# Retrieval cross-attention, causal self-attention and routed attention experts

A Trainium2 kernel in raw Bass, and a series of changes to it. Each change is traced through the code, then its result is given.

The kernel runs three attention stages over four 128-row tiles on one core, with one instruction stream per engine and hand-placed semaphores. First, queries are matched against a long context, the best rows are gathered by GpSimd into `mem`, and a shared-key attention runs on them; a causal self-attention follows, then a router and a loop over attention experts weighted by gates. TensorE forms keys, values, scores and outputs in PSUM banks; Scalar copies and exponentiates, Vector masks, reduces and builds `kblk` and `vblk`, and GpSimd scales the probabilities in `E`. Many buffers have two halves chosen by the tile's parity, and each step waits for a count that grows by a fixed amount per tile. The sync queue issues the loads and reloads expert weights into two slots.

## The inputs

The reference program's inputs, by name, type and shape:

~~~text
x: float32 [8, 64, 256]
ctx_1024: float32 [8, 1024, 256]
L0_xattn_Wq: float32 [256, 256]
L0_xattn_Wkv: float32 [32, 256]
L0_xattn_Wc: float32 [256, 256]
L0_attn_wq: float32 [1024, 256]
L0_attn_wk: float32 [1024, 256]
L0_attn_wv: float32 [1024, 256]
L0_attn_wo: float32 [256, 1024]
L0_ffn_rW1: float32 [128, 256]
L0_ffn_rb1: float32 [128]
L0_ffn_ln_g: float32 [128]
L0_ffn_ln_b: float32 [128]
L0_ffn_rW2: float32 [8, 128]
L0_ffn_rb2: float32 [8]
L0_ffn_qW: float32 [8, 256, 256]
L0_ffn_qb: float32 [8, 256]
L0_ffn_kW: float32 [8, 256, 256]
L0_ffn_kb: float32 [8, 256]
L0_ffn_vW: float32 [8, 256, 256]
L0_ffn_vb: float32 [8, 256]
L0_ffn_oW: float32 [8, 256, 256]
L0_ffn_ob: float32 [8, 256]
~~~

## The kernel

This version passes the check below. Parts that the changes do not touch are left out, as marked.

~~~python
from contextlib import ExitStack
import concourse.bass as bass
from concourse import mybir
F32 = mybir.dt.float32
U32 = mybir.dt.uint32
ALU = mybir.AluOpType
ACT = mybir.ActivationFunctionType
AX = mybir.AxisListType
P = 128
EPS = 1e-5
NORM_GROUPS = [(0, 1, 2, 3), (0, 1), (2, 3), (0, 1), (2, 3), (0, 1, 2, 3)]
class Tile:
    def __init__(self, c, i=None, first=0):
        self.c, self.i = c, i
        self.n = first + c if i is None else 8 * i + (first + c)
        self.two = c % 2
        self.t = c % 4
        self.weights = (c // 4) % 2
        self.expert = c // 4 if i is None else 2 * i + c // 4
    def count(self, per_tile, extra=0):
        return self.n * per_tile + extra
def wait(eng, sem, value):
    if isinstance(value, int) and value <= 0:
        return
    eng.wait_ge(sem, value)
def row_of(dram, e):
    return dram[e] if isinstance(e, int) else dram[bass.ds(e, 1)].squeeze(0)
def build(nc, A):
    x_d, out_d = A["x"], A["out"]
    NT, D, H = 4, 256, 16
    B, L, M = A["ctxT"].shape[0], 64, A["ctxT"].shape[3]
    NE = A["w_qkv"].shape[0]
    C = D // P
    HP = H // 2
    CORE0 = NT
    LAST = NT * NE
    ctx = ExitStack()
    with ctx:
        def sb(name, shape, dt=F32):
            return ctx.enter_context(nc.sbuf_tensor(name, shape, dt))
        def sem(name):
            return ctx.enter_context(nc.semaphore(name))
        bank = [ctx.enter_context(nc.psum_tensor(f"bank{i}", [P, 512], F32)) for i in range(6)]
        match_banks = ctx.enter_context(nc.psum_tensor("bank67", [P, 1024], F32))
# ... lines 45 to 100 left out
        def w_of(which, par):
            return wqkv[:, par, which * C * D:(which + 1) * C * D].rearrange("p (c n) -> p c n", c=C)
        qkT = sb("qkT", [P, 2, 2 * C, P])
        kblk = sb("kblk", [P, 2, C, 2, 8, L])
        vblk = sb("vblk", [P, 2, 2, HP, 32])
        E = sb("E", [P, 2, H, L])
        PT = sb("PT", [P, 2, HP, P])
        OT = sb("OT", [P, NT, C, P])
# ... lines 109 to 113 left out
        ld = {name: sem(f"ld_{name}") for name in (
            "const", "x", "w1", "router", "w2q", "w2k", "w2v", "w2o", "ob")}
        ld_ctx = [sem(f"ld_ctx{b}") for b in range(B)]
        ld_mem = [sem(f"ld_mem{t}") for t in range(NT)]
        ld_wqkv = [sem(f"ld_wqkv{p}") for p in range(2)]
        ld_wo = [sem(f"ld_wo{p}") for p in range(2)]
# ... lines 120 to 129 left out
        memT_made, memT_copied = sem("memT_made"), sem("memT_copied")
        kv1_made, k1_copied, v1_copied = sem("kv1_made"), sem("k1_copied"), sem("v1_copied")
        qk_made, qk_copied = sem("qk_made"), sem("qk_copied")
        kblk_ready = sem("kblk_ready")
        v_made, v_copied = sem("v_made"), sem("v_copied")
        s_made = sem("s_made")
        max_done = sem("max_done")
        sub_done = sem("sub_done")
        exp_done = sem("exp_done")
        sum_done = sem("sum_done")
        recip_done, r_ready = sem("recip_done"), sem("r_ready")
        p_ready = sem("p_ready")
        pT_made, pT_copied = sem("pT_made"), sem("pT_copied")
        o_made, o_copied = sem("o_made"), sem("o_copied")
        y_made = sem("y_made")
        p2_made, p2_act, p2_dve = sem("p2_made"), sem("p2_act"), sem("p2_dve")
        s2_made, s2_masked, s2_max, s2_sub, s2_exp, s2_sum, s2_recip, s2_p = (
            sem(f"s2_{n}") for n in ("made", "masked", "max", "sub", "exp", "sum", "recip", "p"))
        pT2_made, pT2_copied = sem("pT2_made"), sem("pT2_copied")
        o2_made, o2_act, o2_dve = sem("o2_made"), sem("o2_act"), sem("o2_dve")
        y2_made = sem("y2_made")
        h_made, hT_made, hT_copied, l_made = sem("h_made"), sem("hT_made"), sem("hT_copied"), sem("l_made")
        r_chain, r_exp_in, r_exp = sem("r_chain"), sem("r_exp_in"), sem("r_exp")
        h_ready, hid_normed = sem("h_ready"), sem("hid_normed")
        gates_ready, gT_made, gT_copied = sem("gates_ready"), sem("gT_made"), sem("gT_copied")
        y_all = sem("y_all")
        final_ready = sem("final_ready")
        block = ctx.enter_context(nc.Block())
        @block.sync
        def _(sp):
            sp.dma_start(xres[:, :, :], x_d.rearrange("(t p) d -> p t d", p=P)).then_inc(ld["x"], 16)
            sp.dma_start(const[:, :], A["const"]).then_inc(ld["const"], 16)
            sp.dma_start(row_base[:, :], A["row_base"]).then_inc(ld["const"], 16)
            sp.dma_start(w1q[:, :, :], A["w1q"]).then_inc(ld["w1"], 16)
            for b in range(B):
                sp.dma_start(ctxT[:, b], A["ctxT"][b]).then_inc(ld_ctx[b], 16)
                if b == 0:
                    sp.dma_start(w1kv[:, :, :], A["w1kv"]).then_inc(ld["w1"], 16)
                    sp.dma_start(w1c[:, :, :], A["w1c"]).then_inc(ld["w1"], 16)
            for name, dst in (("w2q", w2q), ("w2k", w2k), ("w2v", w2v), ("w2o", w2o)):
                sp.dma_start(dst[:, :, :], A[name]).then_inc(ld[name], 16)
            sp.dma_start(rw1[:, :, :], A["rw1"]).then_inc(ld["router"], 16)
            sp.dma_start(rw2[:, :], A["rw2"]).then_inc(ld["router"], 16)
            for dst, name in ((rb1, "rb1"), (lng, "ln_g"), (lnb, "ln_b"), (rb2, "rb2")):
                sp.dma_start(dst[:, :], A[name].partition_broadcast(P)).then_inc(ld["router"], 16)
            sp.dma_start(ob[:, :], A["ob"]).then_inc(ld["ob"], 16)
            def load_expert(e, par, before):
                wait(sp, qk_made, 4 * before)
                wait(sp, v_made, 4 * before)
                sp.dma_start(wqkv[:, par, :], row_of(A["w_qkv"], e)).then_inc(ld_wqkv[par], 16)
                wait(sp, v_copied, 4 * before)
                sp.dma_start(vb[:, par, :], row_of(A["vb"], e).unsqueeze(0).partition_broadcast(P)).then_inc(ld_vb[par], 16)
                if isinstance(before, int) and before <= 0:
                    pass
                else:
                    sp.wait_ge(y_made, 4 * before + CORE0)
                sp.dma_start(wo[:, par, :, :], row_of(A["w_o"], e)).then_inc(ld_wo[par], 16)
            load_expert(0, 0, 0)
            load_expert(1, 1, 0)
            with sp.Fori(1, NE // 2) as i:
                for par in range(2):
                    load_expert(2 * i + par, par, 2 * i + (par - 1))
            for t in range(NT):
                sp.wait_ge(final_ready, t + 1)
                sp.dma_start(out_d.rearrange("(t p) d -> t p d", p=P)[t], final[:, t, :]).then_inc(stored, 16)
            sp.wait_ge(stored, 16 * NT)
        @block.tensor
        def _(pe):
            mm = nc.tensor.matmul
            def core_scores(T, qT_of, q_ready, q_count):
                pe.wait_ge(kblk_ready, T.count(1, 1))
                if q_ready is not None:
                    pe.wait_ge(q_ready, q_count)
                for c in range(C):
                    wait(pe, sub_done, T.count(2, c - 1))
                    for b in range(2):
                        last = mm(bank[c][64 * b:64 * b + 64, :], qT_of(c, b),
                                  kblk[:, T.two, c, b].rearrange("p h k -> p (h k)"), start=True, stop=True)
                    last.then_inc(s_made, 1)
            def core_transposes(T):
                pe.wait_ge(p_ready, T.count(1, 1))
                for half in range(2):
                    wait(pe, pT_copied, T.count(2, half - 1))
                    for j in range(4):
                        p = 4 * half + j
                        last = nc.tensor.transpose(
                            bank[2 + half][:, j * P:(j + 1) * P],
                            E[:, T.two, 2 * p:2 * p + 2].rearrange("p h k -> p (h k)"), ident)
                    last.then_inc(pT_made, 1)
            def core_heads(T, v_sem, v_count):
                pe.wait_ge(pT_copied, T.count(2, 2))
                pe.wait_ge(v_sem, v_count)
                wait(pe, o_copied, T.count(1))
                for p in range(HP):
                    c, q = p // 4, 32 * (p % 4)
                    for b in range(2):
                        last = mm(bank[4][q:q + 32, c * P + 64 * b:c * P + 64 * b + 64], vblk[:, T.two, b, p, :],
                                  PT[:, T.two, p, 64 * b:64 * b + 64], start=True, stop=True,
                                  tile_position=(0, q))
                last.then_inc(o_made, 1)
            def transpose_xn(first):
                for t in range(NT):
                    pe.wait_ge(ln_done, first + t + 1)
                    for c in range(C):
                        last = nc.tensor.transpose(bank[t][:, c * P:(c + 1) * P], xn[:, t, c * P:(c + 1) * P], ident)
                    last.then_inc(xT_made, 1)
# ... lines 236 to 246 left out
            def match(t):
                wait(pe, match_read, t)
                for b in range(2):
                    pe.wait_ge(ld_ctx[2 * t + b], 16)
                for half in range(M // 512):
                    for b in range(2):
                        for c in range(C):
                            last = mm(bank[6 + half][64 * b:64 * b + 64, :],
                                      q1T[:, c, t * P + 64 * b:t * P + 64 * b + 64],
                                      ctxT[:, 2 * t + b, c, half * 512:(half + 1) * 512],
                                      start=(c == 0), stop=(c == C - 1))
                last.then_inc(match_made, 1)
            def mem_transposes(t):
                pe.wait_ge(ld_mem[t], 16)
                wait(pe, k1_copied, t)
                wait(pe, v1_copied, t)
                for c in range(C):
                    last = nc.tensor.transpose(bank[5][:, c * P:(c + 1) * P], mem[:, t, c * P:(c + 1) * P], ident)
                last.then_inc(memT_made, 1)
            def kv1(t):
                pe.wait_ge(memT_copied, t + 1)
                for c in range(C):
                    mm(bank[5][:, 256:384], w1kr[:, c].rearrange("p h d -> p (h d)"),
                       memT[:, t % 2, c, :], start=(c == 0), stop=(c == C - 1))
                for b in range(2):
                    for h2 in range(2):
                        for c in range(C):
                            last = mm(bank[5][64 * h2:64 * h2 + 64, 384 + 16 * b:400 + 16 * b],
                                      memT[:, t % 2, c, 64 * b:64 * b + 64], w1kv[:, c, 16:32],
                                      start=(c == 0), stop=(c == C - 1))
                last.then_inc(kv1_made, 1)
            def scores1(t):
                core_scores(Tile(t), lambda c, b: q1T[:, c, t * P + 64 * b:t * P + 64 * b + 64], None, 0)
            def heads1(t):
                core_heads(Tile(t), v1_copied, t + 1)
            def y1(t):
                pe.wait_ge(o_copied, t + 1)
                pe.wait_ge(match_read, NT)
                for c in range(C):
                    last = mm(bank[6 + t // 2][:, D * (t % 2):D * (t % 2) + D], OT[:, t, c, :], w1c[:, c, :],
                              start=(c == 0), stop=(c == C - 1))
                last.then_inc(y_made, 1)
# ... lines 289 to 319 left out
            for j, (w, k) in enumerate(outputs):
# ... lines 321 to 323 left out
                if j >= 6:
                    pe.wait_ge(p2_act if j % 2 == 0 else p2_dve, (j - 6) // 2 + 1)
                if w is w2v:
                    wide = w2v[:, :, :].rearrange("p c (h j d) -> p c h j d", h=HP, j=2)
# ... lines 328 to 338 left out
            def scores2(t):
                for half in range(2):
                    wait(pe, s2_masked, 2 * t + half - 1)
                    for j in range(4):
                        for b in range(2):
                            last = mm(bank[half][64 * b:64 * b + 64, j * P:(j + 1) * P],
                                      q2T[:, 4 * half + j, t * P + 64 * b:t * P + 64 * b + 64],
                                      k2blk[:, 4 * half + j, 2 * t + b].rearrange("p j k -> p (j k)"),
                                      start=True, stop=True)
                    last.then_inc(s2_made, 1)
            def transposes2(t):
                pe.wait_ge(s2_p, t + 1)
                for half in range(2):
                    wait(pe, pT2_copied, 2 * t + half - 1)
                    for j in range(4):
                        p = 4 * half + j
                        last = nc.tensor.transpose(bank[2 + half][:, j * P:(j + 1) * P],
                                                   E[:, t % 2, 2 * p:2 * p + 2].rearrange("p h k -> p (h k)"), ident)
                    last.then_inc(pT2_made, 1)
# ... lines 358 to 370 left out
            def y2(t):
                pe.wait_ge(o2_act, 2 * t + 2)
                pe.wait_ge(o2_dve, 2 * t + 2)
                if t == 0:
                    pe.wait_ge(ld["w2o"], 16)
                for p in range(HP):
                    last = mm(bank[6 + t // 2][:, D * (t % 2):D * (t % 2) + D], O2T[:, t % 2, p, :], w2o[:, p, :],
                              start=(p == 0), stop=(p == HP - 1))
                last.then_inc(y2_made, 1)
# ... lines 380 to 400 left out
            def qk(T):
                if T.t == 0:
                    pe.wait_ge(ld_wqkv[T.weights], 16 * (T.c // 8 + 1) if T.i is None else 16 * T.i + 16 * (T.c // 8 + 1))
                wait(pe, qk_copied, T.n - CORE0)
                for j in range(2 * C):
                    w = w_of(j // C, T.weights)
                    for c in range(C):
                        last = mm(bank[5][:, j * P:(j + 1) * P], w[:, c, (j % C) * P:(j % C + 1) * P],
                                  xnT[:, c, T.t * P:(T.t + 1) * P], start=(c == 0), stop=(c == C - 1))
                last.then_inc(qk_made, 1)
            def v(T):
                wait(pe, o_copied, T.n - 1)
                wait(pe, v_copied, T.n - CORE0)
                w = w_of(2, T.weights).rearrange("p c (h j d) -> p c h j d", h=HP, j=2)
                for b in range(2):
                    for h2 in range(2):
                        for c in range(C):
                            last = mm(bank[4][64 * h2:64 * h2 + 64, b * P:(b + 1) * P],
                                      xnT[:, c, T.t * P + 64 * b:T.t * P + 64 * b + 64], w[:, c, :, h2, :],
                                      start=(c == 0), stop=(c == C - 1))
                last.then_inc(v_made, 1)
            def scores3(T):
                core_scores(T, lambda c, b: qkT[:, T.two, c, 64 * b:64 * b + 64], qk_copied, T.n - CORE0 + 1)
            def heads3(T, later_v):
                core_heads(T, v_copied, later_v)
            def y3(T):
                pe.wait_ge(o_copied, T.count(1, 1))
                if T.t == 0:
                    pe.wait_ge(ld_wo[T.weights], 16 * (T.c // 8 + 1) if T.i is None else 16 * T.i + 16 * (T.c // 8 + 1))
                for c in range(C):
                    last = mm(bank[6 + T.t // 2][:, D * (T.t % 2):D * (T.t % 2) + D], OT[:, T.t, c, :],
                              wo[:, T.weights, c, :], start=(T.i is None and T.c in (0, 2) and c == 0), stop=False,
                              skip_group_check=True)
                last.then_inc(y_made, 1)
            def step(k, i=None, bounds=(0, LAST)):
                lo, hi = bounds
                def there(s):
                    return i is not None or lo <= s < hi
                if there(k + 1):
                    qk(Tile(k + 1, i, CORE0))
                if there(k - 1):
                    v(Tile(k - 1, i, CORE0))
                if there(k - 3):
                    y3(Tile(k - 3, i, CORE0))
                if there(k):
                    scores3(Tile(k, i, CORE0))
                if there(k - 1):
                    core_transposes(Tile(k - 1, i, CORE0))
                if there(k - 2):
                    made = Tile(k, i, CORE0).n - CORE0
                    heads3(Tile(k - 2, i, CORE0), min(made, LAST) if i is None else made)
# ... lines 452 to 478 left out
        def _(act):
            def copy(dst, src):
                return nc.scalar.activation(dst, src, ACT.Copy)
            def core_exp(T):
                for c in range(2):
                    act.wait_ge(sub_done, T.count(2, c + 1))
                    part = E[:, T.two, 8 * c:8 * c + 8].rearrange("p h k -> p (h k)")
                    nc.scalar.activation(part, part, ACT.Exp).then_inc(exp_done, 1)
            def core_copy_pT(T):
                wait(act, o_made, T.count(1, -1))
                for half in range(2):
                    act.wait_ge(pT_made, T.count(2, half + 1))
                    copy(PT[:, T.two, 4 * half:4 * half + 4].rearrange("p h q -> p (h q)"),
                         bank[2 + half][:, :]).then_inc(pT_copied, 1)
            def core_copy_o(T):
                wait(act, y_made, T.count(1, -3))
                act.wait_ge(o_made, T.count(1, 1))
                copy(OT[:, T.t].rearrange("p c q -> p (c q)"), bank[4][:, 0:C * P]).then_inc(o_copied, 1)
            def copy_xT(first):
                for t in range(NT):
                    act.wait_ge(xT_made, first + t + 1)
                    copy(xnT[:, :, t * P:(t + 1) * P],
                         bank[t][:, 0:C * P].rearrange("p (c q) -> p c q", c=C)).then_inc(xT_copied, 1)
# ... lines 502 to 505 left out
            def copy_memT(t):
                act.wait_ge(memT_made, t + 1)
                copy(memT[:, t % 2].rearrange("p c q -> p (c q)"), bank[5][:, 0:C * P]).then_inc(memT_copied, 1)
            def copy_k1(t):
                act.wait_ge(kv1_made, t + 1)
                wait(act, kblk_ready, t - 1)
                copy(qkT[:, t % 2, C, :], bank[5][:, 256:384]).then_inc(k1_copied, 1)
            copy_memT(0)
            copy_k1(0)
# ... lines 515 to 533 left out
            for n in range(12):
                j = 2 * n
                act.wait_ge(p2_made, j + 1)
                dst = q2T[:, n, :] if n < HP else v2[:, j - 16].rearrange("p h d -> p (h d)")
                copy(dst, bank[j % 6][:, :]).then_inc(p2_act, 1)
            def exp2(t):
                for half in range(2):
                    act.wait_ge(s2_sub, 2 * t + half + 1)
                    part = E[:, t % 2, 8 * half:8 * half + 8].rearrange("p h k -> p (h k)")
                    nc.scalar.activation(part, part, ACT.Exp).then_inc(s2_exp, 1)
            def copy_pT2(t):
                wait(act, o2_made, 2 * (t - 1))
                for half in range(2):
                    act.wait_ge(pT2_made, 2 * t + half + 1)
                    copy(PT[:, t % 2, 4 * half:4 * half + 4].rearrange("p h q -> p (h q)"),
                         bank[2 + half][:, :]).then_inc(pT2_copied, 1)
            def copy_o2(t):
                wait(act, y2_made, t - 1)
                for half in range(2):
                    act.wait_ge(o2_made, 2 * t + half + 1)
                    copy(O2T[0:64, t % 2, 4 * half:4 * half + 4].rearrange("p h q -> p (h q)"),
                         bank[4][0:64, :]).then_inc(o2_act, 1)
# ... lines 556 to 563 left out
            def copy_qk(T):
                act.wait_ge(qk_made, T.n - CORE0 + 1)
                wait(act, s_made, T.count(2, -2))
                wait(act, kblk_ready, T.count(1, -1))
                for j in range(2 * C):
                    last = nc.scalar.activation(qkT[:, T.two, j, :], bank[5][:, j * P:(j + 1) * P], ACT.Identity,
                                                bias=wqkv[:, T.weights, 3 * C * D + j:3 * C * D + j + 1])
                last.then_inc(qk_copied, 1)
            def step(k, i=None):
                def there(s):
                    return i is not None or 0 <= s < LAST
                if there(k + 1):
                    copy_qk(Tile(k + 1, i, CORE0))
                if there(k - 1):
                    core_copy_pT(Tile(k - 1, i, CORE0))
                if there(k - 2):
                    core_copy_o(Tile(k - 2, i, CORE0))
                if there(k):
                    core_exp(Tile(k, i, CORE0))
            step(-1)
            act.wait_ge(hT_made, 1)
            nc.scalar.activation(hidT[:, :], bank[0][:, :], ACT.Relu).then_inc(hT_copied, 1)
            act.wait_ge(r_exp_in, 1)
            nc.scalar.activation(prob[:, :, :], prob[:, :, :], ACT.Exp).then_inc(r_exp, 1)
            act.wait_ge(gT_made, 1)
            copy(gatesT[:, :], bank[2][0:NE, :]).then_inc(gT_copied, 1)
            for k in range(0, 6):
                step(k)
            with act.Fori(0, 3) as i:
                for k in range(6, 14):
                    step(k, i)
            for k in range(30, LAST + 3):
                step(k)
        @block.gpsimd
        def _(pool):
            nc.gpsimd.memset(vblk[:, :, :, :, :], 0.0).then_inc(vblk_zero, 1)
            def root(group):
                ts = NORM_GROUPS[group]
                sl = slice(ts[0], ts[-1] + 1)
                pool.wait_ge(ln_mom, sum(len(g) for g in NORM_GROUPS[:group + 1]))
                nc.gpsimd.tensor_scalar(rstd[:, sl], moments[:, sl, 1], EPS, None, ALU.add).then_inc(ln_eps, 1)
                pool.wait_ge(ln_eps, group + 1)
                nc.gpsimd.tensor_tensor(rstd[:, sl], rstd[:, sl], minus_half[:, 0:len(ts)], ALU.pow)\
                  .then_inc(ln_rstd, 1)
            def scale(two, r, r_sem, r_count, done):
                pool.wait_ge(r_sem, r_count)
                nc.gpsimd.tensor_tensor(E[:, two], E[:, two], r[:, two, :].unsqueeze(2).to_broadcast([P, H, L]),
                                        ALU.mult).then_inc(done, 1)
            pool.wait_ge(ld["const"], 32)
            root(0)
            pool.wait_ge(ld["w1"], 48)
            nc.gpsimd.tensor_copy(w1kr[:, :, :, :], w1kv[:, :, 0:16].unsqueeze(2).to_broadcast([P, C, 8, 16]))\
              .then_inc(w1kr_ready, 1)
            order = [("g", 0), ("g", 1), ("g", 2), ("s", 0), ("g", 3), ("s", 1), ("s", 2), ("s", 3)]
            for what, t in order:
                if what == "g":
                    pool.wait_ge(rows_ready, t + 1)
                    pool.indirect_dma_start(
                        mem[:, t, :], None, A["ctx"],
                        bass.IndirectOffsetOnAxis(ap=rows[:, t:t + 1], axis=0)).then_inc(ld_mem[t], 16)
                else:
                    scale(t % 2, recip, recip_done, t + 1, p_ready)
            root(1)
            root(2)
            for t in range(NT):
                scale(t % 2, recip, s2_recip, t + 1, s2_p)
            root(3)
            root(4)
            def step(k, i=None):
                def there(s):
                    return i is not None or 0 <= s < LAST
                if there(k):
                    T = Tile(k, i, CORE0)
                    scale(T.two, rgate, r_ready, T.n - CORE0 + 1, p_ready)
            step(-1)
            root(5)
            for k in range(0, 6):
                step(k)
            with pool.Fori(0, 3) as i:
                for k in range(6, 14):
                    step(k, i)
            for k in range(30, LAST + 3):
                step(k)
        @block.vector
        def _(dve):
            ve = nc.vector
            def bc(ap, n):
                return ap.unsqueeze(2).to_broadcast([P, ap.shape[1], n])
            def normalise(group, ts, src, dst, done):
                before = sum(len(g) for g in NORM_GROUPS[:group])
                for j, t in enumerate(ts):
                    ve.bn_stats(stats[:, t], src(t)).then_inc(ln_stat, 1)
                for j, t in enumerate(ts):
                    dve.wait_ge(ln_stat, before + j + 1)
                    ve.bn_aggr(moments[:, t], stats[:, t]).then_inc(ln_mom, 1)
                dve.wait_ge(ln_rstd, group + 1)
                for t in ts:
                    ve.tensor_scalar(dst(t), src(t), moments[:, t, 0:1], rstd[:, t:t + 1],
                                     ALU.subtract, ALU.mult).then_inc(done, 1)
            def core_kblk(T, k_sem, k_count, shared):
                dve.wait_ge(k_sem, k_count)
                wait(dve, s_made, T.count(2, -2))
                if shared:
                    src = qkT[:, T.two, C, :].rearrange("p (b k) -> p b k", b=2).unsqueeze(1).to_broadcast([P, C, 2, L])
                else:
                    src = qkT[:, T.two, C:2 * C].rearrange("p c (b k) -> p c b k", b=2)
                for h in range(8):
                    last = ve.tensor_scalar(kblk[:, T.two, :, :, h, :], src, head_mask[:, h:h + 1], None, ALU.mult)
                last.then_inc(kblk_ready, 1)
            def core_softmax(T):
                for c in range(2):
                    dve.wait_ge(s_made, T.count(2, c + 1))
                    ve.tensor_reduce(mx[:, T.two, 8 * c:8 * c + 8], bank[c][:, :].rearrange("p (h k) -> p h k", h=8),
                                     AX.X, ALU.max).then_inc(max_done, 1)
                wait(dve, pT_made, T.count(2, -2))
                for c in range(2):
                    dve.wait_ge(max_done, T.count(2, c + 1))
                    ve.tensor_tensor(E[:, T.two, 8 * c:8 * c + 8], bank[c][:, :].rearrange("p (h k) -> p h k", h=8),
                                     bc(mx[:, T.two, 8 * c:8 * c + 8], L), ALU.subtract).then_inc(sub_done, 1)
            def core_sum(T, gated):
                wait(dve, p_ready, T.count(1, -1))
                for c in range(2):
                    dve.wait_ge(exp_done, T.count(2, c + 1))
                    ve.tensor_reduce(ssum[:, T.two, 8 * c:8 * c + 8], E[:, T.two, 8 * c:8 * c + 8], AX.X, ALU.add)\
                      .then_inc(sum_done, 1)
                dve.wait_ge(sum_done, T.count(2, 2))
                ve.reciprocal(recip[:, T.two], ssum[:, T.two]).then_inc(recip_done, 1)
                if gated:
                    dve.wait_ge(recip_done, T.count(1, 1))
                    e = T.expert
                    gate = gates[:, T.t, e:e + 1] if isinstance(e, int) else gates[:, T.t, bass.ds(e, 1)]
                    ve.tensor_scalar(rgate[:, T.two], recip[:, T.two], gate, None, ALU.mult).then_inc(r_ready, 1)
            dve.wait_ge(ld["x"], 16)
            normalise(0, NORM_GROUPS[0], lambda t: xres[:, t], lambda t: xn[:, t], ln_done)
            def search(t):
                dve.wait_ge(match_made, t + 1)
                whole = match_banks[:, :]
                ve.max(top8[:, t], whole).then_inc(match_max, 1)
                dve.wait_ge(match_max, t + 1)
                ve.max_index(top8i[:, t], top8[:, t], whole).then_inc(match_read, 1)
                dve.wait_ge(match_read, t + 1)
                ve.tensor_tensor(rows[:, t:t + 1], top8i[:, t, 0:1], row_base[:, t:t + 1], ALU.add)\
                  .then_inc(rows_ready, 1)
            def copy_v1(t):
                dve.wait_ge(k1_copied, t + 1)
                wait(dve, o_made, t - 1)
                for h2 in range(2):
                    r = slice(64 * h2, 64 * h2 + 64)
                    for b in range(2):
                        last = ve.tensor_copy(
                            vblk[r, t % 2, b, :, 16 * h2:16 * h2 + 16],
                            bank[5][r, 384 + 16 * b:400 + 16 * b].unsqueeze(1).to_broadcast([64, HP, 16]))
                last.then_inc(v1_copied, 1)
            def add_y(t, done, count):
                dve.wait_ge(done, count)
                ve.tensor_tensor(xres[:, t], bank[6 + t // 2][:, D * (t % 2):D * (t % 2) + D], xres[:, t], ALU.add)\
                  .then_inc(x_added, 1)
            dve.wait_ge(ld["const"], 32)
            dve.wait_ge(vblk_zero, 1)
            def kv(t):
                core_kblk(Tile(t), k1_copied, t + 1, True)
                copy_v1(t)
            search(0)
            search(1)
            kv(0)
            search(2)
            core_softmax(Tile(0))
            core_sum(Tile(0), False)
            kv(1)
            search(3)
            core_softmax(Tile(1))
            core_sum(Tile(1), False)
            kv(2)
            core_softmax(Tile(2))
            core_sum(Tile(2), False)
            kv(3)
            core_softmax(Tile(3))
            core_sum(Tile(3), False)
            for half in range(2):
                for t in (2 * half, 2 * half + 1):
                    add_y(t, y_made, 2 * half + 2)
                dve.wait_ge(x_added, 2 * half + 2)
                normalise(1 + half, NORM_GROUPS[1 + half], lambda t: xres[:, t], lambda t: xn[:, t], ln_done)
            for n in range(12):
                j = 2 * n + 1
                dve.wait_ge(p2_made, j + 1)
                if n < HP:
                    src = bank[j % 6][:, :].rearrange("p (b k) -> p b k", b=B)
                    for h2 in range(2):
                        last = ve.tensor_scalar(k2blk[:, n, :, h2, :], src, pair_mask[:, h2:h2 + 1], None, ALU.mult)
                else:
                    last = ve.tensor_copy(v2[:, j - 16].rearrange("p h d -> p (h d)"), bank[j % 6][:, :])
                last.then_inc(p2_dve, 1)
            def softmax2(t):
                wait(dve, pT2_made, 2 * (t - 1))
                for half in range(2):
                    hs = slice(8 * half, 8 * half + 8)
                    dve.wait_ge(s2_made, 2 * t + half + 1)
                    ve.tensor_tensor(E[:, t % 2, hs], bank[half][:, :].rearrange("p (h k) -> p h k", h=8),
                                     causal.unsqueeze(1).to_broadcast([P, 8, L]), ALU.add).then_inc(s2_masked, 1)
                for half in range(2):
                    hs = slice(8 * half, 8 * half + 8)
# ... lines 766 to 772 left out
            def sum2(t):
                wait(dve, s2_p, t - 1)
                for half in range(2):
                    hs = slice(8 * half, 8 * half + 8)
                    dve.wait_ge(s2_exp, 2 * t + half + 1)
                    ve.tensor_reduce(ssum[:, t % 2, hs], E[:, t % 2, hs], AX.X, ALU.add).then_inc(s2_sum, 1)
                dve.wait_ge(s2_sum, 2 * t + 2)
                ve.reciprocal(recip[:, t % 2], ssum[:, t % 2]).then_inc(s2_recip, 1)
            def copy_o2(t):
                wait(dve, y2_made, t - 1)
                for half in range(2):
                    dve.wait_ge(o2_made, 2 * t + half + 1)
                    ve.tensor_copy(O2T[64:128, t % 2, 4 * half:4 * half + 4].rearrange("p h q -> p (h q)"),
                                   bank[5][64:128, :]).then_inc(o2_dve, 1)
# ... lines 787 to 801 left out
            def link(ins):
                links[0] += 1
                ins.then_inc(r_chain, 1)
                dve.wait_ge(r_chain, links[0])
            dve.wait_ge(h_made, 1)
            dve.wait_ge(ld["router"], 96)
            h_ps = bank[4][:, :].rearrange("p (t j) -> p t j", t=NT)
            link(ve.tensor_tensor(hid[:, :, :], h_ps, rb1[:, :].unsqueeze(1).to_broadcast([P, NT, P]), ALU.add))
            normalise(5, NORM_GROUPS[5], lambda t: hid[:, t], lambda t: hid[:, t], hid_normed)
            dve.wait_ge(hid_normed, NT)
            link(ve.tensor_tensor(hid[:, :, :], hid[:, :, :], lng[:, :].unsqueeze(1).to_broadcast([P, NT, P]), ALU.mult))
            ve.tensor_tensor(hid[:, :, :], hid[:, :, :], lnb[:, :].unsqueeze(1).to_broadcast([P, NT, P]), ALU.add)\
              .then_inc(h_ready, 1)
            dve.wait_ge(l_made, 1)
            l_ps = bank[1][:, 0:NT * NE].rearrange("p (t e) -> p t e", t=NT)
            link(ve.tensor_tensor(logit[:, :, :], l_ps, rb2[:, :].unsqueeze(1).to_broadcast([P, NT, NE]), ALU.add))
            link(ve.tensor_reduce(rtmp[:, 0, :], logit[:, :, :], AX.X, ALU.max))
            ve.tensor_tensor(prob[:, :, :], logit[:, :, :], bc(rtmp[:, 0, :], NE), ALU.subtract).then_inc(r_exp_in, 1)
            dve.wait_ge(r_exp, 1)
            link(ve.tensor_reduce(rtmp[:, 1, :], prob[:, :, :], AX.X, ALU.add))
            link(ve.reciprocal(rtmp[:, 2, :], rtmp[:, 1, :]))
            link(ve.tensor_tensor(prob[:, :, :], prob[:, :, :], bc(rtmp[:, 2, :], NE), ALU.mult))
            for t in range(NT):
                link(ve.max(ptop[:, t], prob[:, t]))
# ... lines 826 to 828 left out
            for t in range(NT):
                for r in range(2):
                    link(ve.tensor_scalar(pick[:, r, t, :], iota, itopf[:, t, r:r + 1], ptop[:, t, r:r + 1],
                                          ALU.is_equal, ALU.mult))
            link(ve.tensor_tensor(pick[:, 0], pick[:, 0], pick[:, 1], ALU.add))
            link(ve.tensor_reduce(rtmp[:, 3, :], ptop[:, :, 0:2], AX.X, ALU.add))
            link(ve.reciprocal(rtmp[:, 1, :], rtmp[:, 3, :]))
            ve.tensor_tensor(gates[:, :, :], pick[:, 0], bc(rtmp[:, 1, :], NE), ALU.mult).then_inc(gates_ready, 1)
            dve.wait_ge(gates_ready, 1)
            def copy_v(T):
                dve.wait_ge(v_made, T.n - CORE0 + 1)
                wait(dve, o_made, T.count(1, -1))
                if T.t == 0:
                    dve.wait_ge(ld_vb[T.weights], 16 * (T.c // 8 + 1) if T.i is None else 16 * T.i + 16 * (T.c // 8 + 1))
                bias = vb[:, T.weights, :].rearrange("p (h j d) -> p h j d", h=HP, j=2)
                for h2 in range(2):
                    r = slice(64 * h2, 64 * h2 + 64)
                    last = ve.tensor_tensor(
                        vblk[r, T.two, :, :, 16 * h2:16 * h2 + 16],
                        bank[4][r, 0:2 * P].rearrange("p (b h d) -> p b h d", b=2, h=HP),
                        bias[r, :, h2, :].unsqueeze(1).to_broadcast([64, 2, HP, 16]), ALU.add)
                last.then_inc(v_copied, 1)
            def step(k, i=None):
                def there(s):
                    return i is not None or 0 <= s < LAST
                if there(k + 1):
                    T = Tile(k + 1, i, CORE0)
                    core_kblk(T, qk_copied, T.n - CORE0 + 1, False)
                if there(k - 1):
                    copy_v(Tile(k - 1, i, CORE0))
                if there(k):
                    core_softmax(Tile(k, i, CORE0))
                    core_sum(Tile(k, i, CORE0), True)
            for k in range(-1, 6):
                step(k)
            with dve.Fori(0, 3) as i:
                for k in range(6, 14):
                    step(k, i)
            for k in range(30, LAST + 3):
                step(k)
            dve.wait_ge(y_all, 1)
            for t in range(NT):
                ve.tensor_tensor(final[:, t], bank[6 + t // 2][:, D * (t % 2):D * (t % 2) + D], xres[:, t], ALU.add)\
                  .then_inc(final_ready, 1)
def kernel(**inputs):
    import numpy as np
    import concourse.bacc as bacc
    from concourse.bass_utils import run_bass_kernel_spmd
    def halves(w):
        n, k = w.shape
        return np.ascontiguousarray(w.T.reshape(k // P, P, n).transpose(1, 0, 2))
    g = {k: np.asarray(v) for k, v in inputs.items()}
    x, ctx = g["x"], g["ctx_1024"]
# ... lines 882 to 884 left out
    a = {
# ... lines 886 to 890 left out
        "w1c": halves(g["L0_xattn_Wc"]),
        "w2q": halves(g["L0_attn_wq"]),
        "w2k": halves(g["L0_attn_wk"]),
        "w2v": halves(g["L0_attn_wv"]),
        "w2o": halves(g["L0_attn_wo"]),
        "rw1": halves(g["L0_ffn_rW1"]),
        "rw2": np.ascontiguousarray(g["L0_ffn_rW2"].T),
# ... lines 898 to 910 left out
    a["w_o"] = np.ascontiguousarray(np.stack([halves(g["L0_ffn_oW"][e]) for e in range(ne)]))
    row = np.arange(P)[:, None]
    const = np.concatenate([
        np.eye(P),
# ... lines 915 to 920 left out
    a["const"] = np.ascontiguousarray(const)
    a["row_base"] = np.ascontiguousarray(((2 * np.arange(4)[None, :] + row // l) * m).astype(np.uint32))
    nc = bacc.Bacc("TRN2", target_bir_lowering=False, num_devices=1)
    aps, arrays = {}, {}
    for name, v in a.items():
        arrays[f"in_{name}"] = v
        aps[name] = nc.dram_tensor(f"in_{name}", v.shape, mybir.dt.from_np(v.dtype), kind="ExternalInput").ap()
    aps["out"] = nc.dram_tensor("out_0", (b * l, d), F32, kind="ExternalOutput").ap()
# ... lines 929 to 932 left out
~~~

## The check

Each version is built for the chip and then run in the instruction-level simulator with its race detector on. The run must end, and the outputs must be finite and agree with the reference within bounds. A version can fail by a data race (a PSUM bank conflict among them), a semaphore race, a deadlock, NaN or inf, wrong values, a read of memory that it has not written, or a refusal by the build. The simulator fills memory that was never written with NaN and refuses most reads of bytes that still belong to an earlier tile.

## Change 1, to the kernel above

~~~diff
--- before.py
+++ after.py
@@ -705,7 +705,7 @@
                 ve.tensor_tensor(rows[:, t:t + 1], top8i[:, t, 0:1], row_base[:, t:t + 1], ALU.add)\
                   .then_inc(rows_ready, 1)
             def copy_v1(t):
-                dve.wait_ge(k1_copied, t + 1)
+                dve.wait_ge(kv1_made, t + 1)
                 wait(dve, o_made, t - 1)
                 for h2 in range(2):
                     r = slice(64 * h2, 64 * h2 + 64)
~~~

In copy_v1 the Vector engine's first wait becomes kv1_made at t + 1 instead of k1_copied at t + 1. Two things are to be checked: whether copy_v1 never reads bank[5] while the Scalar engine's copy_k1 reads the same bank, and whether kv1_made at t + 1 means that the V columns of bank[5] for tile t are complete.

`kv(t)` calls `core_kblk(Tile(t), k1_copied, t + 1, True)` and then `copy_v1(t)`, both on the Vector queue. `core_kblk` opens with `dve.wait_ge(k_sem, k_count)`, so the queue has already stood until `k1_copied` reached t + 1, and `copy_k1(t)` raises that semaphore when its read of `bank[5][:, 256:384]` completes. The Trainium skill's PSUM page calls the Vector queue strict FIFO, so the reads in `copy_v1(t)` follow. For tiles 0 to 2, Scalar's next use of the bank is `copy_memT(t + 1)`, which needs `memT_made` at t + 2, and `mem_transposes(t + 1)` first waits for `v1_copied` at t + 1. After tile 3 no such copy follows, and `heads1(3)` holds TensorE for `v1_copied` at 4 before the later stages. So Scalar never reads bank[5] while `copy_v1` does.

`kv1(t)` issues two K matmuls (C = 2), then eight V matmuls into columns 384 to 415, and `last.then_inc(kv1_made, 1)` hangs on the eighth. By the skill's TensorE page matmuls complete in program order, so `kv1_made` at t + 1 covers all ten. The same wait for `v1_copied` keeps the next tile out of the bank, so the columns still hold tile t.

Verdict: it passes the check.

Result: the version passed the check.

## Change 2, to the kernel above

This one passes the check and is taken as given; some later changes start from it.

~~~diff
--- before.py
+++ after.py
@@ -597,6 +597,19 @@
         @block.gpsimd
         def _(pool):
             nc.gpsimd.memset(vblk[:, :, :, :, :], 0.0).then_inc(vblk_zero, 1)
+            def core_kblk(T, k_sem, k_count, shared):
+                pool.wait_ge(k_sem, k_count)
+                wait(pool, s_made, T.count(2, -2))
+                if shared:
+                    src = qkT[:, T.two, C, :].rearrange("p (b k) -> p b k", b=2).unsqueeze(1).to_broadcast([P, C, 2, L])
+                else:
+                    src = qkT[:, T.two, C:2 * C].rearrange("p c (b k) -> p c b k", b=2)
+                nc.gpsimd.tensor_tensor(kblk[:, T.two, :, :, 0, :], src,
+                                        head_mask[:, 0:1].unsqueeze(2).unsqueeze(3).to_broadcast([P, C, 2, L]), ALU.mult)
+                for h in range(1, 8):
+                    last = nc.gpsimd.tensor_scalar(kblk[:, T.two, :, :, h, :], src, head_mask[:, h:h + 1], None,
+                                                   ALU.mult)
+                last.then_inc(kblk_ready, 1)
             def root(group):
                 ts = NORM_GROUPS[group]
                 sl = slice(ts[0], ts[-1] + 1)
~~~

## Change 3, on top of change 2

~~~diff
--- before.py
+++ after.py
@@ -627,13 +627,16 @@
             pool.wait_ge(ld["w1"], 48)
             nc.gpsimd.tensor_copy(w1kr[:, :, :, :], w1kv[:, :, 0:16].unsqueeze(2).to_broadcast([P, C, 8, 16]))\
               .then_inc(w1kr_ready, 1)
-            order = [("g", 0), ("g", 1), ("g", 2), ("s", 0), ("g", 3), ("s", 1), ("s", 2), ("s", 3)]
+            order = [("g", 0), ("g", 1), ("k", 0), ("g", 2), ("k", 1), ("s", 0), ("g", 3), ("k", 2), ("s", 1),
+                     ("k", 3), ("s", 2), ("s", 3)]
             for what, t in order:
                 if what == "g":
                     pool.wait_ge(rows_ready, t + 1)
                     pool.indirect_dma_start(
                         mem[:, t, :], None, A["ctx"],
                         bass.IndirectOffsetOnAxis(ap=rows[:, t:t + 1], axis=0)).then_inc(ld_mem[t], 16)
+                elif what == "k":
+                    core_kblk(Tile(t), k1_copied, t + 1, True)
                 else:
                     scale(t % 2, recip, recip_done, t + 1, p_ready)
             root(1)
@@ -645,6 +648,9 @@
             def step(k, i=None):
                 def there(s):
                     return i is not None or 0 <= s < LAST
+                if there(k + 1):
+                    T = Tile(k + 1, i, CORE0)
+                    core_kblk(T, qk_copied, T.n - CORE0 + 1, False)
                 if there(k):
                     T = Tile(k, i, CORE0)
                     scale(T.two, rgate, r_ready, T.n - CORE0 + 1, p_ready)
@@ -742,14 +748,14 @@
             search(2)
             core_softmax(Tile(0))
             core_sum(Tile(0), False)
-            kv(1)
+            copy_v1(1)
             search(3)
             core_softmax(Tile(1))
             core_sum(Tile(1), False)
-            kv(2)
+            copy_v1(2)
             core_softmax(Tile(2))
             core_sum(Tile(2), False)
-            kv(3)
+            copy_v1(3)
             core_softmax(Tile(3))
             core_sum(Tile(3), False)
             for half in range(2):
@@ -864,9 +870,6 @@
             def step(k, i=None):
                 def there(s):
                     return i is not None or 0 <= s < LAST
-                if there(k + 1):
-                    T = Tile(k + 1, i, CORE0)
-                    core_kblk(T, qk_copied, T.n - CORE0 + 1, False)
                 if there(k - 1):
                     copy_v(Tile(k - 1, i, CORE0))
                 if there(k):
~~~

The change adds core_kblk calls to the GpSimd order list and step, and replaces or removes Vector calls that built kblk. Two things are to be checked: whether the GpSimd order of gathers, core_kblk and scale lets every wait be met, and whether each tile's kblk is built by one engine alone, with kblk_ready rising once per tile.

Each ("k", t) waits for `k1_copied` at t + 1, which rests on `ld_mem[t]`; gather t stands ahead of ("k", t) for all four tiles. Its other wait, `wait(pool, s_made, T.count(2, -2))`, is skipped for tiles 0 and 1 and is 2 and 4 for tiles 2 and 3, counts given by the scores of tiles 0 and 1. These waits point at earlier entries.

Vector keeps its own `core_kblk`, and `kv(0)` still calls it for `Tile(0)`, while ("k", 0) makes the same call on GpSimd. Both wait only for `k1_copied` at 1, then write `kblk[:, 0, :, :, h, :]` for h = 0 to 7. The engines have separate instruction streams, and `kblk_ready`, raised by each eighth instruction, is waited for by neither. The two writes of head 0 are unordered: a data race.

The products agree, but `kblk_ready` also rises twice for tile 0, so the wait for 2 in `core_scores(Tile(1))` is met without tile 1's keys. Those raises follow the eighth writes, so the race at head 0 is met first.

Verdict: it fails with a data race.

Result: the version failed with a data race.

~~~text
RaceCondition: Single-core race (core 0)
WRITE(kblk) without proper synchronization with prior op WRITE(kblk) which is DVE instruction #19, but this WRITE is only synchronized with DVE instructions through #18.
Prior Instruction I-2924 : DVE TensorScalarPtr wait:S[k1_copied]>=1 out=[dt.float32@kblk_set:[[4096, 128], [512, 4], [1, 64]]] in=[dt.float32@qkT_set+256:[[1024, 128], [0, 2], [1, 128]], dt.float32@const_set+128:[[214, 128], [1, 1]]] op0=AluOpType.mult reverse0=False op1=AluOpType.bypass reverse1=False apply_transpose=False is_tensor_scalar_addr=False is_scalar_tensor_tensor=False is_tensor_tensor_scan=False negate_second_output=False 
[cut]
~~~

## Change 4, on top of change 2

~~~diff
--- before.py
+++ after.py
@@ -604,9 +604,7 @@
                     src = qkT[:, T.two, C, :].rearrange("p (b k) -> p b k", b=2).unsqueeze(1).to_broadcast([P, C, 2, L])
                 else:
                     src = qkT[:, T.two, C:2 * C].rearrange("p c (b k) -> p c b k", b=2)
-                nc.gpsimd.tensor_tensor(kblk[:, T.two, :, :, 0, :], src,
-                                        head_mask[:, 0:1].unsqueeze(2).unsqueeze(3).to_broadcast([P, C, 2, L]), ALU.mult)
-                for h in range(1, 8):
+                for h in range(8):
                     last = nc.gpsimd.tensor_scalar(kblk[:, T.two, :, :, h, :], src, head_mask[:, h:h + 1], None,
                                                    ALU.mult)
                 last.then_inc(kblk_ready, 1)
@@ -627,7 +625,8 @@
             pool.wait_ge(ld["w1"], 48)
             nc.gpsimd.tensor_copy(w1kr[:, :, :, :], w1kv[:, :, 0:16].unsqueeze(2).to_broadcast([P, C, 8, 16]))\
               .then_inc(w1kr_ready, 1)
-            order = [("g", 0), ("g", 1), ("g", 2), ("s", 0), ("g", 3), ("s", 1), ("s", 2), ("s", 3)]
+            order = [("g", 0), ("g", 1), ("k", 0), ("g", 2), ("k", 1), ("s", 0), ("g", 3), ("k", 2), ("s", 1),
+                     ("k", 3), ("s", 2), ("s", 3)]
             for what, t in order:
                 if what == "g":
                     pool.wait_ge(rows_ready, t + 1)
~~~

The change makes GpSimd's core_kblk use tensor_scalar for all eight heads and adds four "k" entries to the order list. Two things are to be checked: whether each entry of order leads to the operation meant for it, with scale run and p_ready raised once per tile, and whether no GpSimd wait ahead of a gather depends on that gather.

The loop over `order` has two branches, `if what == "g":` and `else:`, and the second runs `scale(t % 2, recip, recip_done, t + 1, p_ready)`. With no branch for "k", each ("k", t) runs `scale`, and the edited `core_kblk` stays uncalled. GpSimd multiplies `E[:, 0]` for tile 0 at ("k", 0) and again at ("s", 0), and `p_ready` rises eight times for four tiles.

Tile 2 reuses `E[:, 0]`. Vector's `core_softmax(Tile(2))` guards its subtraction into E by `wait(dve, pT_made, T.count(2, -2))`, which is 2. `core_transposes` of tile 0 gives that 2 after `p_ready` at 1, and ("k", 0) already supplies the 1. The multiplication at ("s", 0) raises `p_ready` to 3, outside that chain, so its write of `E[:, 0]` and Vector's are unordered: a data race. Values are compared only after the run.

Ahead of ("g", 2) and ("g", 3) stand waits for `recip_done` at 1 and 2, which rest on gathers 0 and 1, the second also on gather 2, all already issued. The gathers are not the fault.

Verdict: it fails with a data race.

Result: the version failed with a data race.

~~~text
RaceCondition: Single-core race (core 0)
WRITE(E) without proper synchronization with prior op WRITE(E) which is Pool instruction #15, but this WRITE is only synchronized with Pool instructions through #14.
Prior Instruction I-2559 :  PL TensorTensor wait:S[recip_done]>=1 out=[dt.float32@E_set:[[2048, 128], [1, 1024]]] in=[dt.float32@E_set:[[2048, 128], [1, 1024]], dt.float32@recip_set:[[32, 128], [1, 16], [0, 64]]] op=AluOpType.mult  update:S[p_ready]++1
Current Instruction I-2783 : DVE TensorTensor wait:S[max_done]>=5 out=[dt.float32@E_set:[[2048, 128], [1, 512]]] in=[dt.float32@bank0_set:[[512, 128], [1, 512]], dt.float32@mx_set:[[32, 128], [1, 8], [0, 64]]] op=AluOpType.subtract  update:S[sub_done]++1
~~~

## Change 5, to the kernel above

~~~diff
--- before.py
+++ after.py
@@ -166,7 +166,8 @@
                 if b == 0:
                     sp.dma_start(w1kv[:, :, :], A["w1kv"]).then_inc(ld["w1"], 16)
                     sp.dma_start(w1c[:, :, :], A["w1c"]).then_inc(ld["w1"], 16)
-            for name, dst in (("w2q", w2q), ("w2k", w2k), ("w2v", w2v), ("w2o", w2o)):
+            for t, (name, dst) in enumerate((("w2q", w2q), ("w2k", w2k), ("w2v", w2v), ("w2o", w2o))):
+                sp.wait_ge(ld_mem[t], 16)
                 sp.dma_start(dst[:, :, :], A[name]).then_inc(ld[name], 16)
             sp.dma_start(rw1[:, :, :], A["rw1"]).then_inc(ld["router"], 16)
             sp.dma_start(rw2[:, :], A["rw2"]).then_inc(ld["router"], 16)
~~~

The change makes the sync queue wait for ld_mem[t] before each of the four loads of w2q, w2k, w2v and w2o. Two things are to be checked: whether each gather that raises ld_mem[t] can finish with only the loads issued ahead of that wait, and whether every reader of data loaded after these waits still waits for that load's own semaphore.

The wait for `ld_mem[0]` stands behind the loads of x, const, row_base, w1q, w1kv, w1c and every ctxT block. Gather t needs `rows_ready` at t + 1 from `search(t)`, which follows `match(t)` and its `ld_ctx` waits. GpSimd's earlier waits on other queues are `ld["const"]` at 32, `ln_mom` at 4 and `ld["w1"]` at 48, all fed by those loads. `search(2)` and `search(3)` follow `kv(0)` and `kv(1)`, and gather 3 follows tile 0's `scale`; these rest on gathers 0 and 1. TensorE's `outputs` loop, which reads w2v, waits at j = 7 for `p2_dve` at 1, raised by Vector behind all four searches and softmaxes, so the loop lies behind the matches. The gathers finish on the earlier loads.

Each delayed load keeps its own increment of 16. `y2` waits for `ld["w2o"]` at 16, Vector for `ld["router"]` at 96, six loads of 16, and `qk`, `copy_v` and `y3` for `ld_wqkv`, `ld_vb` and `ld_wo`. The diff only issues loads later and removes no reader's wait, so each full count still means landed data.

Verdict: it passes the check.

Result: the version passed the check.
